# A change to a kernel

A Trainium2 kernel in raw Bass. Each change is traced through the code before it is run; then its result is given, and at the end why.

## The inputs

From the reference program:

~~~python
kernel_name = 'mk_decoder_postln_d1_seqx_r8_6a2b5c'
~~~

The reference program's inputs, by name, type and shape:

~~~text
x: float32 [32, 64, 128]
ctx_512: float32 [32, 64, 64]
itok_BxS2xS_0_7: int32 [32, 64, 64]
L0_attn_log_dt: float32 [128]
L0_attn_A_real: float32 [128, 32]
L0_attn_A_imag: float32 [128, 32]
L0_attn_C_real: float32 [128, 32]
L0_attn_C_imag: float32 [128, 32]
L0_attn_D: float32 []
L0_xattn_proj_in: float32 [8, 256, 128]
L0_xattn_proj_out: float32 [8, 128, 256]
L0_ffn_W1: float32 [128, 512]
L0_ffn_b1: float32 [512]
L0_ffn_quantum_phases: float32 [512]
L0_ffn_quantum_weights_real: float32 [512]
L0_ffn_quantum_weights_imag: float32 [512]
L0_ffn_W2: float32 [512, 128]
L0_ffn_b2: float32 [128]
~~~

## The kernel

This version passes the check below. Parts that the changes do not touch are left out, as marked.

~~~python
from contextlib import ExitStack
import concourse.bass as bass
from concourse import mybir
F32 = mybir.dt.float32
F32R = mybir.dt.float32r
I32 = mybir.dt.int32
ALU = mybir.AluOpType
ACT = mybir.ActivationFunctionType
AX_X = mybir.AxisListType.X
P = 128
TWO_PI_HI = 6.28125
TWO_PI_LO = 0.0019353071795864769
INV_TWO_PI = 0.15915494309189535
ROUND = 12582912.0
PI_BELOW = 3.1415925
TWO_PI_BELOW = 6.283185
EPS = 1e-5
def view(ap, dims, shift=0):
    return bass.AP(ap.tensor, ap.offset + shift, [list(ap.ap[0])] + [list(d) for d in dims])
SLOTS = {
    "y_turn": -16, "z1": -15, "stats1": -14, "var1": -13, "rstd1": -12, "norm1a": -11, "norm1b": -10,
    "xt_turn": -9, "xt_high": -8, "xt_low": -7,
# ... lines 23 to 28 left out
PER_BLOCK = {"f_first", "f_turn", "f_hid", "f_frac", "f_sine", "f_mix", "f_high", "f_low", "f_second"}
F_STEP = (4, 4, 3, 1)
def s4d_moe_ffn_decoder(nc, x, x_rev, gate_w, gate_id, s4d_par, w_in, w_out, w1, w2, ffn_par,
                        kpad, gates, y_dram, out):
    T = x.shape[1]
    L = gate_w.shape[0] // 2
    H = x.shape[0]
    N = (s4d_par.shape[1] - 2) // 4
    B = T // L
    E, F = gates.shape[0], w1.shape[1]
    NB = w_in.shape[1] // P
    DH = NB // E
    GT = 512
    G = T // GT
    TG = GT // P
    BG = GT // L
    FB = F // P
    LAG = 4
    RING = 5
    JC = 4
    HH = H // 2 // JC
    HQ = H // 4
    assert H == P and L == 64 and B == 32 and FB == 4 and NB == 16 and G == 4 and N == 32 and E == 8
    with ExitStack() as ctx:
        def sb(name, shape, dt=F32):
            return ctx.enter_context(nc.sbuf_tensor(name, shape, dt))
        def sem(name):
            return ctx.enter_context(nc.semaphore(name))
        GS = E * GT
        NGB = 3
# ... lines 59 to 61 left out
        win_raw, wout_raw = gate_g[1][:, 0:NB * P], gate_g[1][:, NB * P:2 * NB * P]
        ids = gate_g[2][:, 0:1024].bitcast(I32)
        gws = gate_g[2][:, 1024:2048]
        mask = [gate_g[2][:, 2048 + 1024 * i:3072 + 1024 * i] for i in range(2)]
        tbuf = sb("tbuf", [P, H // 2 * L])
        toep = tbuf[:, :].rearrange("p (h l) -> p h l", l=L)
        hid = [tbuf[:, 512 * i:512 * i + 512] for i in range(FB)]
        turn = [tbuf[:, 2048 + 512 * i:2560 + 512 * i] for i in range(FB)]
        xs = sb("xs", [P, T])
        scr = sb("scr", [P, 7168])
        xrev = scr[:, 0:2048]
        gsum = scr[:, 2048:4096]
        y_gelu = scr[:, 4096:6144]
        w1_raw = scr[:, 6144:6656]
        w2_raw = scr[:, 6656:7168]
        gated = [scr[:, 512 * i:512 * i + 512] for i in range(RING)]
        whole = [scr[:, 2560 + 512 * i:3072 + 512 * i] for i in range(2)]
        o_sb = scr[:, 6144:6656]
        y_sb = scr[:, 6656:7168]
        fin = scr[:, 5120:5632]
        y_t = [scr[:, 4096 + 512 * i:4608 + 512 * i] for i in range(2)]
        xt_h, xt_l = sb("xt_h", [P, T], F32R), sb("xt_l", [P, T], F32R)
        win_h, win_l = sb("win_h", [P, NB * P], F32R), sb("win_l", [P, NB * P], F32R)
        wout_h, wout_l = sb("wout_h", [P, NB * P], F32R), sb("wout_l", [P, NB * P], F32R)
        w1_h, w1_l = sb("w1_h", [P, F], F32R), sb("w1_l", [P, F], F32R)
# ... lines 87 to 89 left out
        AR = 3
        act_h, act_l = sb("act_h", [P, AR, GT], F32R), sb("act_l", [P, AR, GT], F32R)
        ones = sb("ones", [P, P])
        ident = sb("ident", [P, P])
        pairs = sb("pairs", [P, 32])
        nhalf = sb("nhalf", [P, TG])
        warm = sb("warm", [P, 1])
        kp = sb("kp", [P, 2 * L])
        fc = sb("fc", [P, 4 * FB + 1])
        s4 = sb("s4", [P, 4 * N + 2])
        ar, ai, cr, ci = (s4[:, N * i:N * i + N] for i in range(4))
        ldt, dsk = s4[:, 4 * N:4 * N + 1], s4[:, 4 * N + 1:4 * N + 2]
        NA = N + FB
        ang, kturn, rest, sn, sh, cs, tq = (sb(n, [P, NA]) for n in ("ang", "kturn", "rest", "sn", "sh", "cs", "tq"))
        dt_ = sb("dt_", [P, 1])
        ea, dre, mag, zm, are, den, inv, t0, t1, t2, t3, nr, ni = (
            sb(n, [P, N]) for n in ("ea", "dre", "mag", "zm", "are", "den", "inv", "t0", "t1", "t2", "t3", "nr", "ni"))
        qpow = sb("qpow", [P, 8 * 2 * N])
        ppow = sb("ppow", [P, 8 * 2 * N])
        xn2 = [scr[:, 3584:4096], scr[:, 5632:6144], ppow[:, :]]
# ... lines 110 to 112 left out
        tp = sb("tp", [P, 4 * 2 * N])
        tr = sb("tr", [P, 4 * 2 * N])
        cff, tbias = sb("cff", [P, FB]), sb("tbias", [P, FB])
# ... lines 116 to 121 left out
        bank = ctx.enter_context(nc.psum_tensor("bank", [P, 8, 512], F32))
        o_ps, y_ps = bank[:, 0, :], bank[:, 3, :]
        HR = 3
        h_ps = [bank[:, 4 + i, :] for i in range(HR)]
        def f_ps(m):
            return h_ps[m % FB - 2] if m >= FB * G - 2 else bank[:, 1 + m % 2, :]
        t_ps = bank[:, 7, :]
        names = """par ids gws xrev x win wout w1 w2 ffn kpad ystore gstore store
            cst exp dre mag rest sin zm zhi inv den pp pq red kp qpow
            whi wlo mask gsum gev conv gelu yturn z1 var1 rstd1 xn1 xt xth xtl
            in gated hi lo out oev ot z2 var2 rstd2 xn2 x2t x2h x2l
            fin turn whole fev frac sine mix ah ahp al fout yev yt z3 var3 rstd3 res dchain pchain stats1 stats2 stats3"""
        S = {n: sem("s_" + n) for n in names.split()}
        s_toep = [sem(f"s_toep{c}") for c in range(4)]
        s_gate = [[sem(f"s_gate{g}_{i}") for i in range(2)] for g in range(G)]
        s_yload = [sem(f"s_yload{g}") for g in range(G)]
        s_stats = [S["stats1"], S["stats2"], S["stats3"]]
        s_var, s_rstd = [S["var1"], S["var2"], S["var3"]], [S["rstd1"], S["rstd2"], S["rstd3"]]
        def grp(t, g):
            return t[:, g * GT:(g + 1) * GT]
        def slot(stage, g, f=0):
            t = NB * g + SLOTS[stage]
            if stage in PER_BLOCK:
                return t + F_STEP[g] * f
            return t - (F_STEP[0] - F_STEP[g]) * (FB - 1) if SLOTS[stage] >= SLOTS["y_evac"] else t
        def due(stage, t):
            for g in range(G):
                if stage in PER_BLOCK:
                    for f in range(FB):
                        if slot(stage, g, f) == t:
                            return FB * g + f
                elif slot(stage, g) == t and (g > 0 or SLOTS[stage] > 0):
                    return g
            return None
        LAST_SLOT = slot("norm3", G - 1)
        turn_read = {"y_turn": S["z1"], "xt_turn": S["xtl"], "o_turn": S["z2"], "x2_turn": S["x2l"],
                     "out_turn": S["z3"]}
        turns = [(stage, g) for t in range(LAST_SLOT + 1) for stage in turn_read
                 if (g := due(stage, t)) is not None]
        block = ctx.enter_context(nc.Block())
        @block.sync
        def _(sp):
            sp.dma_start(s4[:, :], s4d_par).then_inc(S["par"], 16)
            sp.dma_start(fc[:, :], ffn_par).then_inc(S["ffn"], 16)
            sp.dma_start(ids, gate_id).then_inc(S["ids"], 16)
            sp.dma_start(gws, gate_w).then_inc(S["gws"], 16)
            sp.dma_start(xrev, x_rev).then_inc(S["xrev"], 16)
            sp.dma_start(xs[:, :], x).then_inc(S["x"], 16)
            sp.wait_ge(S["kp"], 1)
            sp.dma_start(kpad, kp[:, :]).then_inc(S["kpad"], 16)
            sp.wait_ge(S["kpad"], 16)
            for c in range(2):
                for r in range(2):
                    q = 2 * r + c
                    sp.dma_start(toep[L * r:L * r + L, HQ * c:HQ * c + HQ, :],
                                 bass.AP(kpad.tensor, 1 + q * HQ * 2 * L, [[1, L], [2 * L, HQ], [1, L]])) \
                        .then_inc(s_toep[2 * c + r], 16)
            sp.wait_ge(S["gev"], 2)
            for j in range(4):
                sp.dma_start(bass.AP(gates.tensor, j * T, [[T // 2, 2], [4 * T, 2], [1, T // 2]]),
                             gsum[32 * j:32 * j + 2, :].rearrange("q (a t) -> q a t", a=2)).then_inc(S["gstore"], 16)
            sp.wait_ge(S["gelu"], 2)
            for j in range(JC):
                sp.dma_start(bass.AP(y_dram.tensor, j * 2 * HH * L, [[H * L, B], [1, 2 * HH * L]]),
                             y_gelu[32 * j:32 * j + 32, :]).then_inc(S["ystore"], 16)
            sp.wait_ge(S["gstore"], 64)
            def load_gates(g, i):
                if g >= NGB:
                    sp.wait_ge(S["gated"], NB * (g - NGB + 1))
                half = E // 2
                sp.dma_start(gate_g[g % NGB][:, i * half * GT:(i + 1) * half * GT]
                             .rearrange("p (e t) -> p e t", e=half),
                             bass.AP(gates.tensor, i * half * T + g * GT, [[0, P], [T, half], [1, GT]])) \
                    .then_inc(s_gate[g][i], 16)
            def load_y(g):
                if g >= 2:
                    sp.wait_ge(S["yturn"], g - 1)
                sp.dma_start(y_t[g % 2].rearrange("h (b l) -> h b l", l=L),
                             bass.AP(y_dram.tensor, g * BG * H * L, [[L, H], [H * L, BG], [1, L]])) \
                    .then_inc(s_yload[g], 16)
            sp.wait_ge(S["red"], 1)
            load_gates(0, 0)
            sp.wait_ge(S["ystore"], 64)
            load_y(0)
            load_gates(0, 1)
            load_y(1)
            sp.wait_ge(S["wlo"], 10)
            load_gates(1, 0)
            load_gates(1, 1)
            load_y(2)
            sp.wait_ge(S["gsum"], 16)
            load_gates(2, 0)
            load_gates(2, 1)
            load_y(3)
            load_gates(3, 0)
            load_gates(3, 1)
            for g in range(G):
                sp.wait_ge(S["res"], g + 1)
                sp.dma_start(grp(out, g), fin).then_inc(S["store"], 16)
            sp.wait_ge(S["store"], 16 * G)
        @block.gpsimd
        def _(pool):
            chain = [0]
            def link(ins):
                chain[0] += 1
                ins.then_inc(S["pchain"], 1)
                pool.wait_ge(S["pchain"], chain[0])
            tt = nc.gpsimd.tensor_tensor
            nc.gpsimd.memset(pairs[:, :], 0.0).then_inc(S["cst"], 1)
            nc.gpsimd.memset(nhalf[:, :], -0.5).then_inc(S["cst"], 1)
            link(nc.gpsimd.memset(ones[:, :], 1.0))
            pool.wait_ge(S["cst"], 2)
            nc.gpsimd.affine_select(out=ident[:, :], in_=ones[:, :], compare_op=ALU.is_equal, fill=0.0,
                                    base=0, pattern=[[-1, P]], channel_multiplier=1).then_inc(S["cst"], 1)
            pool.wait_ge(S["cst"], 3)
            for q in range(2):
                nc.gpsimd.memset(pairs[L * q:L * q + L, q:q + 1], 1.0).then_inc(S["cst"], 1)
                pool.wait_ge(S["cst"], 4 + q)
            pool.wait_ge(S["par"], 16)
            pool.wait_ge(S["exp"], 1)
            nc.gpsimd.tensor_scalar(are[:, :], ea[:, :], -1.0, None, ALU.mult)
            tt(t0[:, :], ea[:, :], ea[:, :], ALU.mult)
            link(tt(t1[:, :], ai, ai, ALU.mult))
            link(tt(den[:, :], t0[:, :], t1[:, :], ALU.add))
            nc.gpsimd.tensor_scalar(den[:, :], den[:, :], 0.5, None, ALU.mult).then_inc(S["den"], 1)
            pool.wait_ge(S["zm"], 1)
            zc = qpow[:, 3 * N:4 * N]
            tt(t0[:, :], cr, zm[:, :], ALU.mult)
            tt(t1[:, :], ci, zc, ALU.mult)
            tt(t2[:, :], ci, zm[:, :], ALU.mult)
            link(tt(t3[:, :], cr, zc, ALU.mult))
            tt(nr[:, :], t0[:, :], t1[:, :], ALU.add)
            link(tt(ni[:, :], t2[:, :], t3[:, :], ALU.subtract))
            tt(t0[:, :], nr[:, :], are[:, :], ALU.mult)
            tt(t1[:, :], ni[:, :], ai, ALU.mult)
            tt(t2[:, :], ni[:, :], are[:, :], ALU.mult)
            link(tt(t3[:, :], nr[:, :], ai, ALU.mult))
            tt(nr[:, :], t0[:, :], t1[:, :], ALU.add)
            link(tt(ni[:, :], t2[:, :], t3[:, :], ALU.subtract))
            pool.wait_ge(S["inv"], 1)
            tt(ppow[:, 0:N], nr[:, :], inv[:, :], ALU.mult)
            link(tt(ppow[:, N:2 * N], ni[:, :], inv[:, :], ALU.mult))
            for i, m in enumerate((1, 2, 4)):
                pool.wait_ge(S["zhi"], i + 1)
                src = ppow[:, 0:2 * N * m]
                yr = zhi[:, 2 * N * i:2 * N * i + N]
# ... lines 268 to 283 left out
            def weight_low(dst, raw, high, w, i):
                tt(dst[:, w], raw[:, w], high[:, w].bitcast(F32), ALU.subtract).then_inc(S["wlo"], 1)
            i = 0
            for dst, raw, high, count in ((win_l, win_raw, win_h, 4), (wout_l, wout_raw, wout_h, 4),
                                          (w1_l, w1_raw, w1_h, 1), (w2_l, w2_raw, w2_h, 1)):
                pool.wait_ge(S["whi"], {4: 1 + (dst is wout_l), 1: 3 + (dst is w2_l)}[count])
                for c in range(count):
                    weight_low(dst, raw, high, slice(512 * c, 512 * c + 512), i)
                    i += 1
            def inv_std(k, g):
                pool.wait_ge(s_var[k], g + 1)
                if k != 1:
                    link(tt(rs[k][:, :], ve[k][:, :], nhalf[:, :], ALU.pow))
                    tt(shift[k][:, :], nmean[k][:, :], rs[k][:, :], ALU.mult).then_inc(s_rstd[k], 1)
                else:
                    tt(rs[k][:, :], ve[k][:, :], nhalf[:, :], ALU.pow).then_inc(s_rstd[k], 1)
            def low(n):
                pool.wait_ge(S["hi"], n + 1)
                if n >= RING:
                    pool.wait_ge(S["out"], n - RING + 1)
                tt(hb_l[:, n % RING, :], gated[n % RING], hb_h[:, n % RING, :].bitcast(F32), ALU.subtract) \
                    .then_inc(S["lo"], 1)
            inv_std(0, 0)
            for t in range(LAST_SLOT + 1):
# ... lines 308 to 310 left out
                        inv_std(k, g)
                if t < NB * G:
                    low(t)
                elif (m := due("f_high", t)) is not None:
                    pool.wait_ge(S["mix"], m + 1)
                    pool.wait_ge(S["fout"], m - AR + 1)
                    nc.gpsimd.tensor_scalar(act_h[:, m % AR, :], hid[m % FB], 0.0, None, ALU.max) \
                        .then_inc(S["ahp"], 1)
        @block.scalar
        def _(act):
            av = nc.scalar.activation
            act.dma_start(win_raw, w_in).then_inc(S["win"], 16)
            act.dma_start(wout_raw, w_out).then_inc(S["wout"], 16)
            act.dma_start(w1_raw, w1).then_inc(S["w1"], 16)
            act.dma_start(w2_raw, w2).then_inc(S["w2"], 16)
            act.wait_ge(S["cst"], 5)
            av(warm[:, :], nhalf[:, 0:1], ACT.Exp)
            act.wait_ge(S["par"], 16)
            av(dt_[:, :], ldt, ACT.Exp)
            av(ea[:, :], ar, ACT.Exp).then_inc(S["exp"], 1)
            act.wait_ge(S["dre"], 1)
            av(mag[:, :], dre[:, :], ACT.Exp).then_inc(S["mag"], 1)
            act.wait_ge(S["rest"], 1)
            av(sn[:, :], rest[:, :], ACT.Sin)
            av(sh[:, :], rest[:, :], ACT.Sin, scale=0.5).then_inc(S["sin"], 1)
            for arrived, dst, raw in (("win", win_h, win_raw), ("wout", wout_h, wout_raw), ("w1", w1_h, w1_raw),
                                      ("w2", w2_h, w2_raw)):
                act.wait_ge(S[arrived], 16)
                av(dst[:, :], raw, ACT.Copy).then_inc(S["whi"], 1)
            for a in range(2):
                act.wait_ge(S["gsum"], 8 * (a + 1))
                av(gsum[:, 1024 * a:1024 * a + 1024], bank[:, 4 + 2 * a:6 + 2 * a, :].rearrange("p a b -> p (a b)"),
                   ACT.Copy).then_inc(S["gev"], 1)
            for c in range(2):
                act.wait_ge(S["conv"], c + 1)
                av(view(y_gelu, [[2 * GT, 2], [1, GT]], c * GT), bank[:, 2 * c:2 * c + 2, :], ACT.Gelu) \
                    .then_inc(S["gelu"], 1)
            def normalise(buf, k, g, done, tiles=range(TG)):
                act.wait_ge(s_rstd[k], g + 1)
                for c in tiles:
                    last = av(buf[:, c * P:(c + 1) * P], buf[:, c * P:(c + 1) * P], ACT.Identity,
                              bias=shift[k][:, c:c + 1], scale=rs[k][:, c:c + 1])
                last.then_inc(done, 1)
            def xt_high(g):
                act.wait_ge(S["xt"], g + 1)
                av(grp(xt_h, g), t_ps, ACT.Copy).then_inc(S["xth"], 1)
# ... lines 357 to 359 left out
            def high(n):
                act.wait_ge(S["gated"], n + 1)
                if n >= RING:
                    act.wait_ge(S["out"], n - RING + 1)
                av(hb_h[:, n % RING, :], gated[n % RING], ACT.Copy).then_inc(S["hi"], 1)
            def f_turn(m):
                f = m % FB
                act.wait_ge(S["fin"], m + 1)
                if m >= FB:
                    act.wait_ge(S["al"], m - FB + 1)
                av(turn[f], f_ps(m), ACT.Identity, bias=tbias[:, f:f + 1], scale=0.1 * INV_TWO_PI) \
                    .then_inc(S["turn"], 1)
                act.wait_ge(S["turn"], m + 1)
                if m >= 2:
                    act.wait_ge(S["frac"], m - 1)
                av(whole[m % 2], turn[f], ACT.Copy, bias=ROUND).then_inc(S["whole"], 1)
            def f_hid(m):
                f = m % FB
                av(hid[f], f_ps(m), ACT.Identity, bias=fc[:, 3 * FB + f:3 * FB + f + 1]).then_inc(S["fev"], 1)
            def f_sine(m):
                act.wait_ge(S["frac"], m + 1)
                av(turn[m % FB], turn[m % FB], ACT.Sin, scale=-TWO_PI_BELOW).then_inc(S["sine"], 1)
            def f_high(m):
                act.wait_ge(S["mix"], m + 1)
                if m >= AR:
                    act.wait_ge(S["fout"], m - AR + 1)
                av(act_h[:, m % AR, :], hid[m % FB], ACT.Relu).then_inc(S["ah"], 1)
            for t in range(LAST_SLOT + 1):
# ... lines 388 to 399 left out
                if (g := due("x2_high", t)) is not None:
                    act.wait_ge(S["x2t"], g + 1)
                    if g >= 1:
                        act.wait_ge(S["fin"], FB * g)
                    av(x2_h[:, :], t_ps, ACT.Copy).then_inc(S["x2h"], 1)
                if (m := due("f_high", t)) is not None and t < NB * G:
                    f_high(m)
                if (m := due("f_sine", t)) is not None:
                    f_sine(m)
# ... lines 409 to 412 left out
                if (g := due("y_evac", t)) is not None:
                    act.wait_ge(S["fout"], FB * (g + 1))
                    if g >= 1:
                        act.wait_ge(S["yt"], g)
                    av(y_sb, y_ps, ACT.Identity, bias=fc[:, 4 * FB:4 * FB + 1]).then_inc(S["yev"], 1)
                if (g := due("norm3", t)) is not None:
                    normalise(fin, 2, g, S["res"])
        @block.vector
        def _(dve):
            chain = [0]
            def link(ins):
                chain[0] += 1
                ins.then_inc(S["dchain"], 1)
                dve.wait_ge(S["dchain"], chain[0])
            tt, ts, stt = nc.vector.tensor_tensor, nc.vector.tensor_scalar, nc.vector.scalar_tensor_tensor
            nc.vector.memset(kp[:, 0:L], 0.0)
            nc.vector.memset(qpow[:, 0:N], 1.0)
            link(nc.vector.memset(qpow[:, N:2 * N], 0.0))
            dve.wait_ge(S["par"], 16)
            dve.wait_ge(S["ffn"], 16)
            nc.vector.tensor_copy(ang[:, N:NA], fc[:, 0:FB])
            dve.wait_ge(S["exp"], 1)
            ts(dre[:, :], ea[:, :], dt_[:, 0:1], -1.0, ALU.mult, ALU.mult).then_inc(S["dre"], 1)
            link(ts(ang[:, 0:N], ai, dt_[:, 0:1], None, ALU.mult))
            link(ts(kturn[:, :], ang[:, :], INV_TWO_PI, ROUND, ALU.mult, ALU.add))
# ... lines 438 to 451 left out
            def square(dst, src):
                tt(td[:, 0:2 * N], src, src, ALU.mult)
                link(stt(dst[:, N:2 * N], src[:, 0:N], 2.0, src[:, N:2 * N], ALU.mult, ALU.mult))
                return tt(dst[:, 0:N], td[:, 0:N], td[:, N:2 * N], ALU.subtract)
            def times(dst, src, by, m):
                s3 = [[2 * N, m], [N, 2], [1, N]]
                tt(view(td[:, :], s3), view(src, s3), view(by[:, 0:N], [[0, m], [0, 2], [1, N]]), ALU.mult)
                link(tt(view(te[:, :], s3), view(src, s3), view(by[:, N:2 * N], [[0, m], [0, 2], [1, N]]), ALU.mult))
                s2 = [[2 * N, m], [1, N]]
                tt(view(dst, s2), view(td[:, :], s2), view(te[:, :], s2, N), ALU.subtract)
                return tt(view(dst, s2, N), view(td[:, :], s2, N), view(te[:, :], s2), ALU.add)
            def q_(c, m=1):
                return qpow[:, 2 * N * c:2 * N * (c + m)]
# ... lines 465 to 470 left out
            link(times(q_(3), q_(2), q_(1), 1))
            times(q_(5, 3), q_(1, 3), q_(4), 3).then_inc(S["qpow"], 1)
            dve.wait_ge(S["qpow"], 1)
            tt(tq[:, 0:FB], cs[:, N:NA], fc[:, FB:2 * FB], ALU.mult)
            link(tt(kturn[:, 0:FB], sn[:, N:NA], fc[:, 2 * FB:3 * FB], ALU.mult))
            link(tt(tq[:, 0:FB], tq[:, 0:FB], kturn[:, 0:FB], ALU.add))
            stt(cff[:, :], tq[:, 0:FB], 0.1, fc[:, 2 * FB:3 * FB], ALU.mult, ALU.mult)
            link(ts(tbias[:, :], rest[:, N:NA], INV_TWO_PI, None, ALU.mult))
            link(stt(tbias[:, :], fc[:, 3 * FB:4 * FB], 0.1 * INV_TWO_PI, tbias[:, :], ALU.mult, ALU.add))
            for a, m, need in ((0, 4, 2), (4, 2, 3)):
                dve.wait_ge(S["pp"], need)
                part = prod[:, 16 * N * a:16 * N * (a + m)]
# ... lines 483 to 488 left out
            nc.vector.tensor_reduce(kp[:, L + 48:L + 64], view(prod[:, 6 * 16 * N:8 * 16 * N], [[2 * N, 16], [1, N]]),
                                    AX_X, ALU.add).then_inc(S["red"], 1)
            dve.wait_ge(S["red"], 1)
            ts(kp[:, L:L + 1], kp[:, L:L + 1], dsk, None, ALU.add).then_inc(S["kp"], 1)
            dve.wait_ge(S["ids"], 16)
            dve.wait_ge(S["gws"], 16)
            for e in range(E):
                if e >= 2:
                    dve.wait_ge(S["gsum"], 2 * (e - 1))
                stt(mask[e % 2], ids, float(e), gws, ALU.is_equal, ALU.mult).then_inc(S["mask"], 1)
            def stats(src, k):
                for c in range(TG):
                    last = nc.vector.bn_stats(stat[k][:, c, :], src[:, c * P:(c + 1) * P])
                last.then_inc(s_stats[k], 1)
            def variance(k, g):
                dve.wait_ge(s_stats[k], g + 1)
                for c in range(TG):
                    last = nc.vector.bn_aggr(mv[k][:, c, :], stat[k][:, c, :])
                link(last)
                if k != 1:
                    ts(nmean[k][:, :], view(mv[k][:, 0, :], [[2, TG]]), -1.0, None, ALU.mult)
                ts(ve[k][:, :], view(mv[k][:, 0, :], [[2, TG]], 1), EPS, None, ALU.add).then_inc(s_var[k], 1)
            def normalise(buf, k, g, done):
                dve.wait_ge(s_rstd[k], g + 1)
                for c in range(TG):
                    last = ts(buf[:, c * P:(c + 1) * P], buf[:, c * P:(c + 1) * P], mv[k][:, c, 0:1],
                              rs[k][:, c:c + 1], ALU.subtract, ALU.mult)
                last.then_inc(done, 1)
            def add_gelu(g):
                dve.wait_ge(S["yturn"], g + 1)
                if g == 0:
                    dve.wait_ge(S["x"], 16)
                tt(grp(xs, g), t_ps, grp(xs, g), ALU.add).then_inc(S["z1"], 1)
            def xt_low(g):
                dve.wait_ge(S["xth"], g + 1)
                tt(grp(xt_l, g), t_ps, grp(xt_h, g).bitcast(F32), ALU.subtract).then_inc(S["xtl"], 1)
# ... lines 525 to 529 left out
            def gate_block(n):
                g, j = divmod(n, NB)
                if j % (NB // 2) == 0:
                    dve.wait_ge(s_gate[g][j // (NB // 2)], 16)
                dve.wait_ge(S["in"], n + 1)
                if n >= RING:
                    dve.wait_ge(S["hi"], n - RING + 1)
                    dve.wait_ge(S["lo"], n - RING + 1)
                e = j // DH
                stt(gated[n % RING], h_ps[n % HR], 0.0, gate_g[g % NGB][:, e * GT:(e + 1) * GT],
                    ALU.max, ALU.mult).then_inc(S["gated"], 1)
            def f_frac(m):
                dve.wait_ge(S["whole"], m + 1)
                stt(turn[m % FB], whole[m % 2], ROUND, turn[m % FB], ALU.subtract, ALU.subtract) \
                    .then_inc(S["frac"], 1)
            def f_mix(m):
                f = m % FB
                dve.wait_ge(S["sine"], m + 1)
                stt(hid[f], turn[f], cff[:, f:f + 1], hid[f], ALU.mult, ALU.add).then_inc(S["mix"], 1)
            HB = sum(slot("f_high", g, f) < NB * G for g in range(G) for f in range(FB))
            def f_low(m):
                if slot("f_high", *divmod(m, FB)) < NB * G:
                    dve.wait_ge(S["ah"], m + 1)
                else:
                    dve.wait_ge(S["ahp"], m + 1 - HB)
                if m >= AR:
                    dve.wait_ge(S["fout"], m - AR + 1)
                stt(act_l[:, m % AR, :], hid[m % FB], 0.0, act_h[:, m % AR, :].bitcast(F32),
                    ALU.max, ALU.subtract).then_inc(S["al"], 1)
            for t in range(LAST_SLOT + 1):
                if t < NB * G:
# ... lines 561 to 563 left out
                if (g := due("xt_low", t)) is not None:
                    xt_low(g)
                for k, z, src in ((0, "z1", lambda g: grp(xs, g)), (1, "z2", lambda g: xn2[g % 3]),
                                  (2, "z3", lambda g: fin)):
                    if (g := due(f"stats{k + 1}", t)) is not None:
                        dve.wait_ge(S[z], g + 1)
                        stats(src(g), k)
                    if (g := due(f"var{k + 1}", t)) is not None:
                        variance(k, g)
                if (g := due("z2", t)) is not None:
                    dve.wait_ge(S["ot"], g + 1)
                    tt(xn2[g % 3], t_ps, grp(xs, g), ALU.add).then_inc(S["z2"], 1)
                if (g := due("norm2", t)) is not None:
                    normalise(xn2[g % 3], 1, g, S["xn2"])
                if (g := due("x2_low", t)) is not None:
                    dve.wait_ge(S["x2h"], g + 1)
                    if g >= 1:
                        dve.wait_ge(S["fin"], FB * g)
                    tt(x2_l[:, :], t_ps, x2_h[:, :].bitcast(F32), ALU.subtract).then_inc(S["x2l"], 1)
                if (m := due("f_low", t)) is not None:
                    f_low(m)
# ... lines 585 to 587 left out
                    f_frac(m)
                if (g := due("z3", t)) is not None:
                    dve.wait_ge(S["yt"], g + 1)
                    if g >= 1:
                        dve.wait_ge(S["store"], 16 * g)
                    tt(fin, t_ps, xn2[g % 3], ALU.add).then_inc(S["z3"], 1)
        @block.tensor
        def _(pe):
            mm = nc.tensor.matmul
            pe.wait_ge(S["cst"], 5)
            for e in range(E):
                pe.wait_ge(S["mask"], e + 1)
                for i in range(2):
                    mm(bank[32 * (e % 4):32 * (e % 4) + 32, 4 + 2 * (e // 4) + i, :], pairs[:, :],
                       mask[e % 2][:, i * 512:(i + 1) * 512], start=True, stop=True).then_inc(S["gsum"], 1)
            pe.wait_ge(S["xrev"], 16)
            xr = xrev.rearrange("p (b h) -> p h b", b=B)
            for c in range(2):
                pe.wait_ge(s_toep[2 * c], 16)
                pe.wait_ge(s_toep[2 * c + 1], 16)
                for i in range(HH // 2):
                    for r in range(2):
                        for j in range(JC):
                            last = mm(bank[32 * j:32 * j + 32, 2 * c + r, i * L:(i + 1) * L],
                                      xr[L * r:L * r + L, HH * j + HH // 2 * c + i, :],
                                      toep[L * r:L * r + L, HQ * c + HH // 2 * j + i, :], start=True, stop=True)
                last.then_inc(S["conv"], 1)
            def three(dst, wh, wl, vh, vl, first, last):
                mm(dst, wh, vh, start=first, stop=False)
                mm(dst, wl, vh, start=False, stop=False)
                return mm(dst, wh, vl, start=False, stop=last)
            def turn4(dst, src, done):
                for c in range(TG):
                    last = nc.tensor.transpose(dst[:, c * P:(c + 1) * P], src[:, c * P:(c + 1) * P], ident[:, :])
                last.then_inc(S[done], 1)
            def y_turn(g):
                pe.wait_ge(s_yload[g], 16)
                turn4(t_ps, y_t[g % 2], "yturn")
            def xt_turn(g):
                pe.wait_ge(S["xn1"], 2 * g + 2)
                turn4(t_ps, grp(xs, g), "xt")
# ... lines 629 to 632 left out
            def before_read(stage, g):
                i = turns.index((stage, g))
                before, k = turns[i - 1] if i else ("xt_turn", 0)
                pe.wait_ge(turn_read[before], k + 1)
            def first_product(n):
                g, j = divmod(n, NB)
                if j == 0:
                    pe.wait_ge(S["xtl"], g + 1)
                if n >= HR:
                    pe.wait_ge(S["gated"], n - HR + 1)
                w = slice(j * P, (j + 1) * P)
                three(h_ps[n % HR], win_h[:, w], win_l[:, w], grp(xt_h, g), grp(xt_l, g), True, True) \
                    .then_inc(S["in"], 1)
            def second_product(n):
                g, j = divmod(n, NB)
                if n == 0:
                    pe.wait_ge(S["gelu"], 2)
                if j == 0 and g >= 1:
                    pe.wait_ge(S["oev"], g)
                pe.wait_ge(S["lo"], n + 1)
                w = slice(j * P, (j + 1) * P)
                r = n % RING
                three(o_ps, wout_h[:, w], wout_l[:, w], hb_h[:, r, :], hb_l[:, r, :], j == 0, j == NB - 1) \
                    .then_inc(S["out"], 1)
            def f_first(m):
                f = m % FB
                if f == 0:
                    pe.wait_ge(S["x2l"], m // FB + 1)
                if m >= FB * G - 2:
                    pe.wait_ge(S["gated"], NB * G)
                elif m >= 2:
                    pe.wait_ge(S["fev"], m - 1)
                w = slice(f * P, (f + 1) * P)
                three(f_ps(m), w1_h[:, w], w1_l[:, w], x2_h[:, :], x2_l[:, :], True, True) \
                    .then_inc(S["fin"], 1)
            def f_second(m):
                f = m % FB
                if f == 0 and m >= FB:
                    pe.wait_ge(S["yev"], m // FB)
                pe.wait_ge(S["al"], m + 1)
                w = slice(f * P, (f + 1) * P)
                r = m % AR
                three(y_ps, w2_h[:, w], w2_l[:, w], act_h[:, r, :], act_l[:, r, :], f == 0, f == FB - 1) \
                    .then_inc(S["fout"], 1)
# ... lines 677 to 703 left out
def kernel(**inputs):
# ... lines 705 to 714 left out
    def halves(v):
        return v.reshape(2, b // 2, l, l).transpose(0, 2, 1, 3).reshape(2 * l, t // 2)
    def blocks(v):
        return v.reshape(-1, 128).T
# ... lines 719 to 738 left out
    for name, v in laid.items():
        v = _np.ascontiguousarray(v)
        arrays[f"in_{name}_dram"] = v
        args.append(nc.dram_tensor(f"in_{name}_dram", v.shape, _mybir.dt.from_np(v.dtype), kind="ExternalInput").ap())
    fp32 = _mybir.dt.float32
    args.append(nc.dram_tensor("kpad", (h, 2 * l), fp32, kind="Internal").ap())
    args.append(nc.dram_tensor("gates", (experts, t), fp32, kind="Internal").ap())
    args.append(nc.dram_tensor("y_dram", (b, h, l), fp32, kind="Internal").ap())
    args.append(nc.dram_tensor("out_0_dram", (128, t), fp32, kind="ExternalOutput").ap())
# ... lines 748 to 752 left out
~~~

## The check

Each version is built for the chip and then run in the instruction-level simulator with its race detector on. The run must end, and the outputs must be finite and agree with the reference within bounds. A version can fail by a data race, a semaphore race, a deadlock, NaN or inf, wrong values, a read of memory that it has not written, or a refusal by the build. The simulator fills memory that was never written with NaN and refuses most reads of bytes that still belong to an earlier tile.

## Change 1, to the kernel above

~~~diff
--- before.py
+++ after.py
@@ -64,7 +64,7 @@
         gws = gate_g[2][:, 1024:2048]
         mask = [gate_g[2][:, 2048 + 1024 * i:3072 + 1024 * i] for i in range(2)]
         tbuf = sb("tbuf", [P, H // 2 * L])
-        toep = tbuf[:, :].rearrange("p (h l) -> p h l", l=L)
+        toep = tbuf[:, :].rearrange("p (c v) -> p c v", c=2)
         hid = [tbuf[:, 512 * i:512 * i + 512] for i in range(FB)]
         turn = [tbuf[:, 2048 + 512 * i:2560 + 512 * i] for i in range(FB)]
         xs = sb("xs", [P, T])
@@ -78,8 +78,8 @@
         whole = [scr[:, 2560 + 512 * i:3072 + 512 * i] for i in range(2)]
         o_sb = scr[:, 6144:6656]
         y_sb = scr[:, 6656:7168]
-        fin = scr[:, 5120:5632]
         y_t = [scr[:, 4096 + 512 * i:4608 + 512 * i] for i in range(2)]
+        fin = [scr[:, 5120:5632], y_t[0]]
         xt_h, xt_l = sb("xt_h", [P, T], F32R), sb("xt_l", [P, T], F32R)
         win_h, win_l = sb("win_h", [P, NB * P], F32R), sb("win_l", [P, NB * P], F32R)
         wout_h, wout_l = sb("wout_h", [P, NB * P], F32R), sb("wout_l", [P, NB * P], F32R)
@@ -95,6 +95,7 @@
         nhalf = sb("nhalf", [P, TG])
         warm = sb("warm", [P, 1])
         kp = sb("kp", [P, 2 * L])
+        kt = sb("kt", [L, P])
         fc = sb("fc", [P, 4 * FB + 1])
         s4 = sb("s4", [P, 4 * N + 2])
         ar, ai, cr, ci = (s4[:, N * i:N * i + N] for i in range(4))
@@ -102,8 +103,8 @@
         NA = N + FB
         ang, kturn, rest, sn, sh, cs, tq = (sb(n, [P, NA]) for n in ("ang", "kturn", "rest", "sn", "sh", "cs", "tq"))
         dt_ = sb("dt_", [P, 1])
-        ea, dre, mag, zm, are, den, inv, t0, t1, t2, t3, nr, ni = (
-            sb(n, [P, N]) for n in ("ea", "dre", "mag", "zm", "are", "den", "inv", "t0", "t1", "t2", "t3", "nr", "ni"))
+        ea, dre, mag, zm, are, den, inv, t0, t1, t2, t3 = (
+            sb(n, [P, N]) for n in ("ea", "dre", "mag", "zm", "are", "den", "inv", "t0", "t1", "t2", "t3"))
         qpow = sb("qpow", [P, 8 * 2 * N])
         ppow = sb("ppow", [P, 8 * 2 * N])
         xn2 = [scr[:, 3584:4096], scr[:, 5632:6144], ppow[:, :]]
@@ -126,7 +127,7 @@
         def f_ps(m):
             return h_ps[m % FB - 2] if m >= FB * G - 2 else bank[:, 1 + m % 2, :]
         t_ps = bank[:, 7, :]
-        names = """par ids gws xrev x win wout w1 w2 ffn kpad ystore gstore store
+        names = """nhalf kzero kturn kt par ids gws xrev x win wout w1 w2 ffn kpad ystore gstore store
             cst exp dre mag rest sin zm zhi inv den pp pq red kp qpow
             whi wlo mask gsum gev conv gelu yturn z1 var1 rstd1 xn1 xt xth xtl
             in gated hi lo out oev ot z2 var2 rstd2 xn2 x2t x2h x2l
@@ -154,6 +155,8 @@
                     return g
             return None
         LAST_SLOT = slot("norm3", G - 1)
+        TB = 2 * FB + 1
+        TE = G * FB - 2
         turn_read = {"y_turn": S["z1"], "xt_turn": S["xtl"], "o_turn": S["z2"], "x2_turn": S["x2l"],
                      "out_turn": S["z3"]}
         turns = [(stage, g) for t in range(LAST_SLOT + 1) for stage in turn_read
@@ -163,28 +166,37 @@
         def _(sp):
             sp.dma_start(s4[:, :], s4d_par).then_inc(S["par"], 16)
             sp.dma_start(fc[:, :], ffn_par).then_inc(S["ffn"], 16)
+            sp.wait_ge(S["kzero"], 1)
+            sp.dma_start(bass.AP(kpad.tensor, 0, [[2 * L * HQ, 4], [L, HQ], [1, L]]), kp[:, 0:L]) \
+                .then_inc(S["kpad"], 16)
             sp.dma_start(ids, gate_id).then_inc(S["ids"], 16)
             sp.dma_start(gws, gate_w).then_inc(S["gws"], 16)
+            sp.dma_start(win_raw, w_in).then_inc(S["win"], 16)
+            sp.dma_start(wout_raw, w_out).then_inc(S["wout"], 16)
             sp.dma_start(xrev, x_rev).then_inc(S["xrev"], 16)
+            sp.dma_start(w1_raw, w1).then_inc(S["w1"], 16)
+            sp.dma_start(w2_raw, w2).then_inc(S["w2"], 16)
             sp.dma_start(xs[:, :], x).then_inc(S["x"], 16)
-            sp.wait_ge(S["kp"], 1)
-            sp.dma_start(kpad, kp[:, :]).then_inc(S["kpad"], 16)
-            sp.wait_ge(S["kpad"], 16)
+            sp.wait_ge(S["kt"], 1)
+            sp.dma_start(bass.AP(kpad.tensor, L * HQ, [[HQ, L], [2 * L * HQ, 4], [1, HQ]]),
+                         kt[:, :].rearrange("l (q h) -> l q h", q=4)).then_inc(S["kpad"], 16)
+            sp.wait_ge(S["kpad"], 32)
             for c in range(2):
                 for r in range(2):
-                    q = 2 * r + c
-                    sp.dma_start(toep[L * r:L * r + L, HQ * c:HQ * c + HQ, :],
-                                 bass.AP(kpad.tensor, 1 + q * HQ * 2 * L, [[1, L], [2 * L, HQ], [1, L]])) \
+                    sp.dma_start(toep[L * r:L * r + L, c, :],
+                                 bass.AP(kpad.tensor, (2 * r + c) * 2 * L * HQ + HQ, [[HQ, L], [1, L * HQ]])) \
                         .then_inc(s_toep[2 * c + r], 16)
             sp.wait_ge(S["gev"], 2)
             for j in range(4):
                 sp.dma_start(bass.AP(gates.tensor, j * T, [[T // 2, 2], [4 * T, 2], [1, T // 2]]),
                              gsum[32 * j:32 * j + 2, :].rearrange("q (a t) -> q a t", a=2)).then_inc(S["gstore"], 16)
-            sp.wait_ge(S["gelu"], 2)
-            for j in range(JC):
-                sp.dma_start(bass.AP(y_dram.tensor, j * 2 * HH * L, [[H * L, B], [1, 2 * HH * L]]),
-                             y_gelu[32 * j:32 * j + 32, :]).then_inc(S["ystore"], 16)
-            sp.wait_ge(S["gstore"], 64)
+            for c in range(2):
+                sp.wait_ge(S["gelu"], c + 1)
+                for j in range(JC):
+                    sp.dma_start(bass.AP(y_dram.tensor, (j * 2 * HH + HH // 2 * c) * L,
+                                         [[H * L, B], [HH * L, 2], [1, HH // 2 * L]]),
+                                 view(y_gelu[32 * j:32 * j + 32, :], [[HH * L, 2], [1, HH // 2 * L]],
+                                      HH // 2 * L * c)).then_inc(S["ystore"], 16)
             def load_gates(g, i):
                 if g >= NGB:
                     sp.wait_ge(S["gated"], NB * (g - NGB + 1))
@@ -199,10 +211,11 @@
                 sp.dma_start(y_t[g % 2].rearrange("h (b l) -> h b l", l=L),
                              bass.AP(y_dram.tensor, g * BG * H * L, [[L, H], [H * L, BG], [1, L]])) \
                     .then_inc(s_yload[g], 16)
+            sp.wait_ge(S["ystore"], 16 * 2 * JC)
+            load_y(0)
+            sp.wait_ge(S["gstore"], 64)
             sp.wait_ge(S["red"], 1)
             load_gates(0, 0)
-            sp.wait_ge(S["ystore"], 64)
-            load_y(0)
             load_gates(0, 1)
             load_y(1)
             sp.wait_ge(S["wlo"], 10)
@@ -217,7 +230,7 @@
             load_gates(3, 1)
             for g in range(G):
                 sp.wait_ge(S["res"], g + 1)
-                sp.dma_start(grp(out, g), fin).then_inc(S["store"], 16)
+                sp.dma_start(grp(out, g), fin[g % 2]).then_inc(S["store"], 16)
             sp.wait_ge(S["store"], 16 * G)
         @block.gpsimd
         def _(pool):
@@ -227,16 +240,16 @@
                 ins.then_inc(S["pchain"], 1)
                 pool.wait_ge(S["pchain"], chain[0])
             tt = nc.gpsimd.tensor_tensor
+            nc.gpsimd.memset(nhalf[:, :], -0.5).then_inc(S["nhalf"], 1)
             nc.gpsimd.memset(pairs[:, :], 0.0).then_inc(S["cst"], 1)
-            nc.gpsimd.memset(nhalf[:, :], -0.5).then_inc(S["cst"], 1)
             link(nc.gpsimd.memset(ones[:, :], 1.0))
-            pool.wait_ge(S["cst"], 2)
+            pool.wait_ge(S["cst"], 1)
             nc.gpsimd.affine_select(out=ident[:, :], in_=ones[:, :], compare_op=ALU.is_equal, fill=0.0,
                                     base=0, pattern=[[-1, P]], channel_multiplier=1).then_inc(S["cst"], 1)
-            pool.wait_ge(S["cst"], 3)
+            pool.wait_ge(S["cst"], 2)
             for q in range(2):
                 nc.gpsimd.memset(pairs[L * q:L * q + L, q:q + 1], 1.0).then_inc(S["cst"], 1)
-                pool.wait_ge(S["cst"], 4 + q)
+                pool.wait_ge(S["cst"], 3 + q)
             pool.wait_ge(S["par"], 16)
             pool.wait_ge(S["exp"], 1)
             nc.gpsimd.tensor_scalar(are[:, :], ea[:, :], -1.0, None, ALU.mult)
@@ -244,23 +257,23 @@
             link(tt(t1[:, :], ai, ai, ALU.mult))
             link(tt(den[:, :], t0[:, :], t1[:, :], ALU.add))
             nc.gpsimd.tensor_scalar(den[:, :], den[:, :], 0.5, None, ALU.mult).then_inc(S["den"], 1)
+            tt(t0[:, :], cr, are[:, :], ALU.mult)
+            tt(t1[:, :], ci, ai, ALU.mult)
+            tt(t2[:, :], ci, are[:, :], ALU.mult)
+            link(tt(t3[:, :], cr, ai, ALU.mult))
+            nri = tp[:, 0:2 * N]
+            tt(nri[:, 0:N], t0[:, :], t1[:, :], ALU.add)
+            link(tt(nri[:, N:2 * N], t2[:, :], t3[:, :], ALU.subtract))
+            pool.wait_ge(S["inv"], 1)
+            pair = [[N, 2], [1, N]]
+            link(tt(view(nri, pair), view(nri, pair), view(inv[:, :], [[0, 2], [1, N]]), ALU.mult))
             pool.wait_ge(S["zm"], 1)
             zc = qpow[:, 3 * N:4 * N]
-            tt(t0[:, :], cr, zm[:, :], ALU.mult)
-            tt(t1[:, :], ci, zc, ALU.mult)
-            tt(t2[:, :], ci, zm[:, :], ALU.mult)
-            link(tt(t3[:, :], cr, zc, ALU.mult))
-            tt(nr[:, :], t0[:, :], t1[:, :], ALU.add)
-            link(tt(ni[:, :], t2[:, :], t3[:, :], ALU.subtract))
-            tt(t0[:, :], nr[:, :], are[:, :], ALU.mult)
-            tt(t1[:, :], ni[:, :], ai, ALU.mult)
-            tt(t2[:, :], ni[:, :], are[:, :], ALU.mult)
-            link(tt(t3[:, :], nr[:, :], ai, ALU.mult))
-            tt(nr[:, :], t0[:, :], t1[:, :], ALU.add)
-            link(tt(ni[:, :], t2[:, :], t3[:, :], ALU.subtract))
-            pool.wait_ge(S["inv"], 1)
-            tt(ppow[:, 0:N], nr[:, :], inv[:, :], ALU.mult)
-            link(tt(ppow[:, N:2 * N], ni[:, :], inv[:, :], ALU.mult))
+            nz, nc_ = tr[:, 0:2 * N], tr[:, 2 * N:4 * N]
+            tt(view(nz, pair), view(nri, pair), view(zm[:, :], [[0, 2], [1, N]]), ALU.mult)
+            link(tt(view(nc_, pair), view(nri, pair), view(zc, [[0, 2], [1, N]]), ALU.mult))
+            tt(ppow[:, 0:N], nz[:, 0:N], nc_[:, N:2 * N], ALU.add)
+            link(tt(ppow[:, N:2 * N], nz[:, N:2 * N], nc_[:, 0:N], ALU.subtract))
             for i, m in enumerate((1, 2, 4)):
                 pool.wait_ge(S["zhi"], i + 1)
                 src = ppow[:, 0:2 * N * m]
@@ -311,7 +324,7 @@
                         inv_std(k, g)
                 if t < NB * G:
                     low(t)
-                elif (m := due("f_high", t)) is not None:
+                if (m := due("f_high", t)) is not None and TB <= m < TE:
                     pool.wait_ge(S["mix"], m + 1)
                     pool.wait_ge(S["fout"], m - AR + 1)
                     nc.gpsimd.tensor_scalar(act_h[:, m % AR, :], hid[m % FB], 0.0, None, ALU.max) \
@@ -319,11 +332,7 @@
         @block.scalar
         def _(act):
             av = nc.scalar.activation
-            act.dma_start(win_raw, w_in).then_inc(S["win"], 16)
-            act.dma_start(wout_raw, w_out).then_inc(S["wout"], 16)
-            act.dma_start(w1_raw, w1).then_inc(S["w1"], 16)
-            act.dma_start(w2_raw, w2).then_inc(S["w2"], 16)
-            act.wait_ge(S["cst"], 5)
+            act.wait_ge(S["nhalf"], 1)
             av(warm[:, :], nhalf[:, 0:1], ACT.Exp)
             act.wait_ge(S["par"], 16)
             av(dt_[:, :], ldt, ACT.Exp)
@@ -337,6 +346,8 @@
                                       ("w2", w2_h, w2_raw)):
                 act.wait_ge(S[arrived], 16)
                 av(dst[:, :], raw, ACT.Copy).then_inc(S["whi"], 1)
+            act.wait_ge(S["kturn"], 1)
+            av(kt[:, :], bank[0:L, 0, 0:P], ACT.Copy).then_inc(S["kt"], 1)
             for a in range(2):
                 act.wait_ge(S["gsum"], 8 * (a + 1))
                 av(gsum[:, 1024 * a:1024 * a + 1024], bank[:, 4 + 2 * a:6 + 2 * a, :].rearrange("p a b -> p (a b)"),
@@ -369,6 +380,8 @@
                     act.wait_ge(S["al"], m - FB + 1)
                 av(turn[f], f_ps(m), ACT.Identity, bias=tbias[:, f:f + 1], scale=0.1 * INV_TWO_PI) \
                     .then_inc(S["turn"], 1)
+                if m >= TB:
+                    return
                 act.wait_ge(S["turn"], m + 1)
                 if m >= 2:
                     act.wait_ge(S["frac"], m - 1)
@@ -402,7 +415,7 @@
                     if g >= 1:
                         act.wait_ge(S["fin"], FB * g)
                     av(x2_h[:, :], t_ps, ACT.Copy).then_inc(S["x2h"], 1)
-                if (m := due("f_high", t)) is not None and t < NB * G:
+                if (m := due("f_high", t)) is not None and not TB <= m < TE:
                     f_high(m)
                 if (m := due("f_sine", t)) is not None:
                     f_sine(m)
@@ -416,7 +429,7 @@
                         act.wait_ge(S["yt"], g)
                     av(y_sb, y_ps, ACT.Identity, bias=fc[:, 4 * FB:4 * FB + 1]).then_inc(S["yev"], 1)
                 if (g := due("norm3", t)) is not None:
-                    normalise(fin, 2, g, S["res"])
+                    normalise(fin[g % 2], 2, g, S["res"])
         @block.vector
         def _(dve):
             chain = [0]
@@ -425,7 +438,7 @@
                 ins.then_inc(S["dchain"], 1)
                 dve.wait_ge(S["dchain"], chain[0])
             tt, ts, stt = nc.vector.tensor_tensor, nc.vector.tensor_scalar, nc.vector.scalar_tensor_tensor
-            nc.vector.memset(kp[:, 0:L], 0.0)
+            nc.vector.memset(kp[:, 0:L], 0.0).then_inc(S["kzero"], 1)
             nc.vector.memset(qpow[:, 0:N], 1.0)
             link(nc.vector.memset(qpow[:, N:2 * N], 0.0))
             dve.wait_ge(S["par"], 16)
@@ -471,12 +484,6 @@
             link(times(q_(3), q_(2), q_(1), 1))
             times(q_(5, 3), q_(1, 3), q_(4), 3).then_inc(S["qpow"], 1)
             dve.wait_ge(S["qpow"], 1)
-            tt(tq[:, 0:FB], cs[:, N:NA], fc[:, FB:2 * FB], ALU.mult)
-            link(tt(kturn[:, 0:FB], sn[:, N:NA], fc[:, 2 * FB:3 * FB], ALU.mult))
-            link(tt(tq[:, 0:FB], tq[:, 0:FB], kturn[:, 0:FB], ALU.add))
-            stt(cff[:, :], tq[:, 0:FB], 0.1, fc[:, 2 * FB:3 * FB], ALU.mult, ALU.mult)
-            link(ts(tbias[:, :], rest[:, N:NA], INV_TWO_PI, None, ALU.mult))
-            link(stt(tbias[:, :], fc[:, 3 * FB:4 * FB], 0.1 * INV_TWO_PI, tbias[:, :], ALU.mult, ALU.add))
             for a, m, need in ((0, 4, 2), (4, 2, 3)):
                 dve.wait_ge(S["pp"], need)
                 part = prod[:, 16 * N * a:16 * N * (a + m)]
@@ -490,6 +497,12 @@
                                     AX_X, ALU.add).then_inc(S["red"], 1)
             dve.wait_ge(S["red"], 1)
             ts(kp[:, L:L + 1], kp[:, L:L + 1], dsk, None, ALU.add).then_inc(S["kp"], 1)
+            tt(tq[:, 0:FB], cs[:, N:NA], fc[:, FB:2 * FB], ALU.mult)
+            link(tt(kturn[:, 0:FB], sn[:, N:NA], fc[:, 2 * FB:3 * FB], ALU.mult))
+            link(tt(tq[:, 0:FB], tq[:, 0:FB], kturn[:, 0:FB], ALU.add))
+            stt(cff[:, :], tq[:, 0:FB], 0.1, fc[:, 2 * FB:3 * FB], ALU.mult, ALU.mult)
+            link(ts(tbias[:, :], rest[:, N:NA], INV_TWO_PI, None, ALU.mult))
+            link(stt(tbias[:, :], fc[:, 3 * FB:4 * FB], 0.1 * INV_TWO_PI, tbias[:, :], ALU.mult, ALU.add))
             dve.wait_ge(S["ids"], 16)
             dve.wait_ge(S["gws"], 16)
             for e in range(E):
@@ -539,19 +552,22 @@
                 stt(gated[n % RING], h_ps[n % HR], 0.0, gate_g[g % NGB][:, e * GT:(e + 1) * GT],
                     ALU.max, ALU.mult).then_inc(S["gated"], 1)
             def f_frac(m):
-                dve.wait_ge(S["whole"], m + 1)
+                if m < TB:
+                    dve.wait_ge(S["whole"], m + 1)
+                else:
+                    dve.wait_ge(S["turn"], m + 1)
+                    link(ts(whole[m % 2], turn[m % FB], ROUND, None, ALU.add))
                 stt(turn[m % FB], whole[m % 2], ROUND, turn[m % FB], ALU.subtract, ALU.subtract) \
                     .then_inc(S["frac"], 1)
             def f_mix(m):
                 f = m % FB
                 dve.wait_ge(S["sine"], m + 1)
                 stt(hid[f], turn[f], cff[:, f:f + 1], hid[f], ALU.mult, ALU.add).then_inc(S["mix"], 1)
-            HB = sum(slot("f_high", g, f) < NB * G for g in range(G) for f in range(FB))
             def f_low(m):
-                if slot("f_high", *divmod(m, FB)) < NB * G:
-                    dve.wait_ge(S["ah"], m + 1)
+                if TB <= m < TE:
+                    dve.wait_ge(S["ahp"], m + 1 - TB)
                 else:
-                    dve.wait_ge(S["ahp"], m + 1 - HB)
+                    dve.wait_ge(S["ah"], m + 1 if m < TB else m + 1 - (TE - TB))
                 if m >= AR:
                     dve.wait_ge(S["fout"], m - AR + 1)
                 stt(act_l[:, m % AR, :], hid[m % FB], 0.0, act_h[:, m % AR, :].bitcast(F32),
@@ -564,7 +580,7 @@
                 if (g := due("xt_low", t)) is not None:
                     xt_low(g)
                 for k, z, src in ((0, "z1", lambda g: grp(xs, g)), (1, "z2", lambda g: xn2[g % 3]),
-                                  (2, "z3", lambda g: fin)):
+                                  (2, "z3", lambda g: fin[g % 2])):
                     if (g := due(f"stats{k + 1}", t)) is not None:
                         dve.wait_ge(S[z], g + 1)
                         stats(src(g), k)
@@ -588,13 +604,15 @@
                     f_frac(m)
                 if (g := due("z3", t)) is not None:
                     dve.wait_ge(S["yt"], g + 1)
-                    if g >= 1:
-                        dve.wait_ge(S["store"], 16 * g)
-                    tt(fin, t_ps, xn2[g % 3], ALU.add).then_inc(S["z3"], 1)
+                    if g >= 2:
+                        dve.wait_ge(S["store"], 16 * (g - 1))
+                    tt(fin[g % 2], t_ps, xn2[g % 3], ALU.add).then_inc(S["z3"], 1)
         @block.tensor
         def _(pe):
             mm = nc.tensor.matmul
-            pe.wait_ge(S["cst"], 5)
+            pe.wait_ge(S["cst"], 4)
+            pe.wait_ge(S["kp"], 1)
+            nc.tensor.transpose(bank[0:L, 0, 0:P], kp[:, L:2 * L], ident[:, :]).then_inc(S["kturn"], 1)
             for e in range(E):
                 pe.wait_ge(S["mask"], e + 1)
                 for i in range(2):
@@ -610,7 +628,7 @@
                         for j in range(JC):
                             last = mm(bank[32 * j:32 * j + 32, 2 * c + r, i * L:(i + 1) * L],
                                       xr[L * r:L * r + L, HH * j + HH // 2 * c + i, :],
-                                      toep[L * r:L * r + L, HQ * c + HH // 2 * j + i, :], start=True, stop=True)
+                                      view(toep[L * r:L * r + L, c, :], [[HQ, L]], HH // 2 * j + i), start=True, stop=True)
                 last.then_inc(S["conv"], 1)
             def three(dst, wh, wl, vh, vl, first, last):
                 mm(dst, wh, vh, start=first, stop=False)
~~~

### Trace

1. Hunks in order.
 - `toep` becomes `[p, c, v]` over `tbuf`.
 - `fin` becomes `[scr 5120:5632, y_t[0]]`, and `y_t[0]` is scr 4096:4608.
 - `kt [64,128]` is added; `nr`, `ni` go.
 - Semaphores `nhalf kzero kturn kt` are added.
 - `TB = 9`, `TE = 14`.
 - sync: zero half of `kpad` early, weight loads moved here, `kt` store, four `toep` loads, two-part y store, `load_y(0)` earlier, stores from `fin[g % 2]`.
 - gpsimd: `cst` renumbered, coefficient algebra reordered in `tp`/`tr`, `f_high` for m 9..13.
 - scalar: `kt` evacuation, early return in `f_turn`, `f_high` for the other m.
 - vector: `kzero`, `cff`/`tbias` moved, own rounding for m >= 9, `z3` waits one store less.
 - tensor: transpose of `kp` into bank 0, strided moving operand.

2. Toeplitz data. HQ = 32, L = 64. The transpose gives `kt[l,h] = kp[h, 64+l]`. The store puts it at q*4096 + 2048 + 32*l + h'. The zero store fills q*4096 + 0..2047. The load reads q*4096 + 32 + 32*p + v; with v = 32*j + h' that is row 1+p+j of channel h'. The old load read `kpad[h, 1+p+j]`, so the values match. The matmul view takes step 32, count 64, start 8*j+i, at most 31. That is the old `HQ * c + HH // 2 * j + i` within quarter c. Closed.

3. Does `kpad` mix semaphore counts? Two DMAs share `S["kpad"]`, but the only wait is `sp.wait_ge(S["kpad"], 32)`, the total. Closed by that line. The zero store has destination dims 4 x 32 x 64 against a 128 x 64 source: equal element count and equal flat order. Whether the builder wants equal ranks is not shown.

4. Does the `kt` path deadlock? Tensor waits `cst` 4 (pairs, ident, two column memsets) and `kp` 1. Scalar reaches `kturn` after the four weight copies, whose loads sync issues before `sp.wait_ge(S["kt"], 1)`. No cycle. Bank 0 is next written by the convolution, behind `s_toep`, which follows `kt`. The gate matmuls use banks 4 to 7, so the scalar read of bank 0 collides with none of them.

5. `cst` and `nhalf`: pairs 1, ident 2, columns 3 and 4; the tensor wait of 4 agrees. Scalar waits `nhalf` itself before `warm`. Pool reads `nhalf` in `inv_std` long after later Pool instructions were waited on through `pchain`, and both touch the same partitions per core. Closed.

6. Coefficients. Old: c times conj(z-1), then times conj(a), then `inv`. New: `nri` is (cr*are+ci*ai, ci*are-cr*ai), scaled by `inv`, then `nz[r] + nc_[i]` and `nz[i] - nc_[r]`, which is the same conj product. `t0`..`t3` are rewritten only after the linked sum that read them. `tp` is 256 wide and `nri` takes 64; `tr` takes 128. `den` is signalled before `zm` and `inv` are awaited, so the moved waits close no cycle. Bodies using `tp`/`tr` later are left out.

7. y store. Scalar writes columns 1024*r + 512*c. The new store c reads [[1024,2],[1,512]] from 512*c and writes DRAM offset (32*j+8*c)*64 with step 1024: the same channels. Eight DMAs give 128, and `16 * 2 * JC` is 128, the total. `load_y(0)` comes after that wait. `gates` is still read behind `gstore` 64, and `gate_g[0]` behind `red`. Closed.

8. `f_high` counts. Pool handles m = 9..13, so `ahp` waits are 1..5. Scalar makes `ah` 1..9 for m = 0..8, then 10 and 11 for m = 14, 15; `m + 1 - 5` gives 10 and 11. `act_h` slot for m = 9 is 0, last used by m = 6, and Pool waits `fout` 7. For m = 14 the slot is 2, last Pool's m = 11, and scalar waits `fout` 12. Closed. The exact `f_*` slot values are left out, so the interleaving rests on stage order.

9. Rounding on vector. For m = 9, `whole[1]` was last written by scalar at m = 7 and read by vector's own `f_frac(7)`. For m = 10, `whole[0]` was last written for m = 8, behind the `whole` 9 wait. `turn` is waited before, and `link` separates write and read. `whole` counts stop at 9 and no later wait asks for more. Closed.

10. `cff`/`tbias` still precede the masks on vector, and their users come after products that depend on `mask`. The last `link` covers them. Closed.

11. `fin[1]` over `y_t[0]`: the last loads there are `load_y(0)` and `load_y(2)`, read by `y_turn(2)` at slot 16. Vector's `z1` for g = 2, at slot 17, waits `yturn` 3; `z3` for g = 1 follows its group's feed-forward in the same queue. No `load_y` for g = 4 exists. Overlap with `xn2` (3584:4096, 5632:6144) or `gated` (0:2560): none.

12. `fin` reuse. Vector now has `if g >= 2: dve.wait_ge(S["store"], 16 * (g - 1))`. Sync issues store g after `res` g+1 with no wait between stores. Before the change, `z3(1)` waited 16, and `res` 2 follows `z3(1)`, so store 1 could never be issued before store 0 had landed. Now `z3(1)` has no store wait. Trip: norm3(0) raises `res` to 1, store 0 starts from `fin[0]`; `z3(1)` fills `fin[1]`, norm3(1) raises `res` to 2, store 1 starts. `z3(2)` then waits for 16.
 Is that 16 necessarily store 0's? Both DMAs increment the same semaphore. The Trainium skill's DMA page states that the engines of a DMA post separate increments, that completion is not FIFO per issuing engine, and that two DMAs in flight on one semaphore can fill each other's count. So store 1's increments can meet the wait while store 0 still reads `fin[0]`, which `z3(2)` then overwrites.

13. Does anything else order store 0 before `z3(2)` or store 1? Sync waits only `res` between stores; the 64 wait is at the end. `z3(3)` waits 32 with store 2 possibly in flight, the same fault. Nothing orders store 1's issue after the wait of `z3(2)`: `res` 2 comes from scalar's norm3(1), a group earlier. Every other shared DMA semaphore in print is waited at its total, and concurrent loads have their own (`s_gate`, `s_yload`, `s_toep`).

14. Space: `kt` adds 512 bytes per partition and `nr`, `ni` free 256; the total cannot be formed from the printed lines.

15. Weighing. Data layout, algebra and the new counts all close. The open fault is `store`: double-buffered `fin` puts two DMAs in flight on one semaphore with partial waits of 16 and 32. The memory overwrite is its consequence, so the semaphore is what should be reported first. A pass remains possible if the simulator orders same-queue completions. The forecast is a semaphore race.

Verdict before the run: it fails with a semaphore race (chance of passing: 30 in 100).

### Result

The version failed with a semaphore race.

~~~text
SemaphoreRace: DVE (I-1560) waits for semaphore $117 s_store >= 16, which can be met by SP (I-108) (incremented it to 16) and also by SP (I-110) (incremented it to 32): on hardware the wait may pass after either.
~~~

## Trying a fix

Step 12 found this. `s_store` is `S["store"]`: SP (I-108) and SP (I-110) are stores 0 and 1, and the wait of 16 is `z3(2)`'s. The repair needs one completion count per `fin` buffer; `z3(3)`'s wait of 32 has the same slip.

~~~diff
--- before.py
+++ after.py
@@ -137,4 +137,5 @@
         s_gate = [[sem(f"s_gate{g}_{i}") for i in range(2)] for g in range(G)]
         s_yload = [sem(f"s_yload{g}") for g in range(G)]
+        s_store = [S["store"], sem("s_store1")]
         s_stats = [S["stats1"], S["stats2"], S["stats3"]]
         s_var, s_rstd = [S["var1"], S["var2"], S["var3"]], [S["rstd1"], S["rstd2"], S["rstd3"]]
@@ -231,6 +232,7 @@
             for g in range(G):
                 sp.wait_ge(S["res"], g + 1)
-                sp.dma_start(grp(out, g), fin[g % 2]).then_inc(S["store"], 16)
-            sp.wait_ge(S["store"], 16 * G)
+                sp.dma_start(grp(out, g), fin[g % 2]).then_inc(s_store[g % 2], 16)
+            for c in range(2):
+                sp.wait_ge(s_store[c], 16 * (G // 2))
         @block.gpsimd
         def _(pool):
@@ -606,5 +608,5 @@
                     dve.wait_ge(S["yt"], g + 1)
                     if g >= 2:
-                        dve.wait_ge(S["store"], 16 * (g - 1))
+                        dve.wait_ge(s_store[g % 2], 16 * (g // 2))
                     tt(fin[g % 2], t_ps, xn2[g % 3], ALU.add).then_inc(S["z3"], 1)
         @block.tensor
~~~

Each buffer's two stores now count alone. Store 2 follows `res` 3, hence `z3(2)` and its wait of 16 on buffer 0; store 3 likewise follows `z3(3)` on buffer 1. The final waits are 32 each, matching two stores apiece. One semaphore is added, and the total stays likely below the 256 on the core, of which some are reserved. The remaining risk is a fault in the large rest of the change that this race hid, such as an ordering in left-out lines. Chance of passing: 83 in 100.

The patched version failed with a data race.

~~~text
RaceCondition: Single-core race (core 0)
WRITE(nmean2) without proper synchronization with prior op READ(nmean2) which is Pool instruction #138, but this WRITE is only synchronized with Pool instructions through #136.
Prior Instruction I-433 :  PL TensorTensor wait:S[s_pchain]>=19 out=[dt.float32@shift2_set:[[4, 128], [1, 4]]] in=[dt.float32@nmean2_set:[[4, 128], [1, 4]], dt.float32@rs2_set:[[4, 128], [1, 4]]] op=AluOpType.mult  update:S[s_rstd3]++1
Current Instruction I-1589 : DVE TensorScalarPtr wait:S[s_dchain]>=44 out=[dt.float32@nmean2_set:[[4, 128], [1, 4]]] in=[dt.float32@mv2_set:[[8, 128], [2, 4]], -1] op0=AluOpType.mult reverse0=False op1=AluOpType.bypass reverse1=False apply_transpose=False is_tensor_scalar_addr=False is_scalar_tensor_tensor=False is_tensor_tensor_scan=False negate_second_output=False 
~~~

### A second try, on top of the first

The store race is gone, and another fault that it hid shows. Pool I-433, the multiply in `inv_std` for k = 2, reads `nmean2` as Pool instruction #138. DVE I-1589, the `nmean` write in `variance` for a later group, knows Pool only through #136. Before the change, `z3(g)` waited for store g - 1, which follows `res` g and so both `rstd3` g and `norm3(g - 1)`. Change 1's `16 * (g - 1)` removed that order. The same slip leaves `ve[2]` open, as well as `rs[2]` and `shift[2]`, which Pool rewrites after `var3` while scalar may still read them. A wait for `res` g in `variance(2, g)` orders all four. Waiting for `rstd3` alone would leave scalar's reads open, and the wait in `z3` would undo the double buffer.

~~~diff
--- before.py
+++ after.py
@@ -518,4 +518,6 @@
             def variance(k, g):
                 dve.wait_ge(s_stats[k], g + 1)
+                if k == 2 and g >= 1:
+                    dve.wait_ge(S["res"], g)
                 for c in range(TG):
                     last = nc.vector.bn_aggr(mv[k][:, c, :], stat[k][:, c, :])
~~~

`res` g is raised after scalar's last read of `rs[2]` and `shift[2]`, itself behind Pool's `rstd3` g, so DVE's rewrites and Pool's next `inv_std` follow every reader. No cycle is expected: the old `z3(g)` waited for more, at an earlier slot. `z3` itself still runs ahead on the other `fin` buffer. No semaphore or space is added. The main risk is another order that the old store wait gave in left-out lines. Chance of passing: 86 in 100.

The patched version passed the check.

The run confirms both repairs in the simulator (not run on a chip): separate store counts, and the `res` wait that restores the order for statistics buffers. DVE gives up running `bn_aggr` and its later queue ahead of `norm3(g - 1)`; placing the wait after `link(last)` would free `bn_aggr`; that was not run. No run tested the scalar's reads of `rs[2]` and `shift[2]` alone, and whether another wait already orders them depends on slot values that are left out. The second try's "the wait in `z3` would undo the double buffer" holds for the old store wait. It would not hold for a `res` wait there, which does not wait for store g - 1 to land.

## Why change 1 failed

By the DMA page of the Trainium skill, DMAs in flight on one semaphore can fill each other's count, and completion is not FIFO per issuing engine. On a chip, `z3` may overwrite `fin[0]` while store 0 reads it.

Once two stores may be in flight, a wait for the first alone needs a count that the second cannot fill; one semaphore per buffer gives it. Store 2's increments are ordered after the wait that they could otherwise meet.

The second rule: a buffer shared between engines may be rewritten only after its last reader's completion is known. One store wait had protected both `fin` and the single-buffered `nmean`, `ve`, `rs` and `shift`.

The trace in hindsight. Steps 12 and 13 decided the first fault, by asking whose increments make up the count and whether sync orders the stores. Step 15's doubt, that the simulator might order same-queue completions, is settled by the first message. What the trace lacked is the other use of the removed wait: step 12 followed `fin` only, and no step asked what else of group g - 1 the wait of `z3(g)` had closed. The second message showed that. Step 8 leaned on left-out slot values and step 14 formed no space total; no run failed on either.

To carry over. When a store buffer is doubled and the wait for its store moves one group later, check whether two DMAs can now be in flight on the one semaphore that a partial count waits on, and which single buffers the old wait also protected.
